# Fixed choice of the pooled time steps, decoupled from load order, with an earlier W2 transpose schedule

A Trainium2 kernel in raw Bass, reviewed for correctness before it was run.

## The reference

~~~python
import numpy as np
import jax
import jax.numpy as jnp
def _softmax(x, axis=-1):
    return jax.nn.softmax(x, axis=axis)
def _gelu(x):
    return jax.nn.gelu(x, approximate=True)
def _silu(x):
    return jax.nn.silu(x)
def _sigmoid(x):
    return jax.nn.sigmoid(x)
def _layernorm(x, axis=-1, eps=1e-05):
    m = jnp.mean(x, axis=axis, keepdims=True)
    v = jnp.var(x, axis=axis, keepdims=True)
    return (x - m) / jnp.sqrt(v + eps)
def _scatter_add(tgt, idx, src, axis=0):
    return tgt.at[idx].add(src)
def _segment_sum(src, seg, n):
    return jax.ops.segment_sum(src, seg, n)
kernel_name = 'mk_rec_standalone_d1_rec_r8_17ae1a'
def setup_inputs(seed: int=0):
    np.random.seed(seed)
    _w = jnp.asarray
    def _rec_inputs():
        import jax
        import jax.numpy as jnp
        _rk = jax.random.key(seed)
        r_x = -0.000104943 + 0.999951 * jax.random.normal(jax.random.fold_in(_rk, 1), (1024, 24, 1024), jnp.float32)
        return r_x
    r_x = _rec_inputs()
    def _L0_rec_setup():
        import jax, jax.numpy as jnp
        import numpy as np
        B = 1024
        T = 24
        S = 1024
        key = jax.random.key(seed)
        k1, k2, k3, k4, k5 = jax.random.split(key, 5)
        x = jax.random.normal(k1, (B, T, S), dtype=jnp.float32)
        W1 = jax.random.normal(k2, (S, T), dtype=jnp.float32) * (1.0 / np.sqrt(T))
        b1 = jax.random.normal(k3, (S,), dtype=jnp.float32) * 0.01
        W2 = jax.random.normal(k4, (S, S), dtype=jnp.float32) * (1.0 / np.sqrt(S))
        b2 = jax.random.normal(k5, (S,), dtype=jnp.float32) * 0.01
        return {'x': x, 'W1': W1, 'b1': b1, 'W2': W2, 'b2': b2}
    _L0_rec_all = _L0_rec_setup()
    _L0_rec_in = {k: v for k, v in _L0_rec_all.items() if k in ('W1', 'b1', 'W2', 'b2')}
    del _L0_rec_all
    return {'r_x': r_x, 'L0_rec_W1': _L0_rec_in['W1'], 'L0_rec_b1': _L0_rec_in['b1'], 'L0_rec_W2': _L0_rec_in['W2'], 'L0_rec_b2': _L0_rec_in['b2']}
def reference(r_x, L0_rec_W1, L0_rec_b1, L0_rec_W2, L0_rec_b2):
    import jax
    import jax.numpy as jnp
    def _L0_rec_ref(x, W1, b1, W2, b2):
        import jax, jax.numpy as jnp
        import numpy as np
        B = 1024
        T = 24
        S = 1024
        h = jax.nn.sigmoid(jnp.einsum('bts,st->bs', x, W1) + b1)
        return h @ W2.T + b2
    y = _L0_rec_ref(r_x, L0_rec_W1, L0_rec_b1, L0_rec_W2, L0_rec_b2)
    return y
_drawn_inputs = setup_inputs
def setup_inputs(seed=0):
    import zlib
    import numpy as np
    out = dict(_drawn_inputs(seed))
    spreads = {}
    factors = {'L0_rec_b1': 8.0, 'L0_rec_b2': 3.149}
    for name, (base, spread) in spreads.items():
        noise = np.random.default_rng([zlib.crc32(name.encode()), seed]).standard_normal(out[name].shape)
        drawn = base * np.exp(spread * noise) if base else spread * noise
        out[name] = jnp.asarray(drawn.astype(out[name].dtype))
    for name, factor in factors.items():
        out[name] = (out[name] * factor).astype(out[name].dtype)
    return out
~~~

## The kernel before

This version deadlocked:

~~~text
DeadlockException: Deadlock detected!
simulate(): machine quiescent with 53 timeline(s) still parked — deadlock:
  core 0 I-2774: parked on SemWait { wait: SyncWait { sync_type: semaphore, id: 121, ant_name: Some("unit_turned"), wait_mode: sem_ge_imm, wait_value: Some(37), wait_reg: None }, receive_overhead_ns: 11 }
  core 0 I-3815: parked on SemWait { wait: SyncWait { sync_type: semaphore, id: 118, ant_name: Some("w2_turned"), wait_mode: sem_ge_imm, wait_value: Some(8), wait_reg: None }, receive_overhead_ns: 8 }
  core 0 I-3817: parked on DeviceAcquire { device: Engine { engine: Activation, component: WAIT_STAGE }, role: OTHER, parts: DeviceParts { mask: 65535, mode: 0 } }
  core 0 I-3819: parked on DeviceAcquire { device: Engine { engine: Activation, component: WAIT_STAGE }, role: OTHER, parts: DeviceParts { mask: 65535, mode: 0 } }
  core 0 I-3821: parked on DeviceAcquire { device: Engine { engine: Activation, component: WAIT_STAGE }, role: OTHER, parts: DeviceParts { mask: 65535, mode: 0 } }
  core 0 I-3823: parked on DeviceAcquire { device: Engine { engine: Activation, component: WAIT_STAGE }, role: OTHER, parts: DeviceParts { mask: 65535, mode: 0 } }
  core 0 I-3825: parked on DeviceAcquire { device: Engine { engine: Activation, component: WAIT_STAGE }, role: OTHER, parts: DeviceParts { mask: 65535, mode: 0 } }
  core 0 I-3827: parked on DeviceAcquire { device: Engine { engine: Activation, component: WAIT_STAGE }, role: OTHER, parts: DeviceParts { mask: 65535, mode: 0 } }
[cut]
~~~

~~~python
from contextlib import ExitStack
import concourse.bass as bass
from concourse import mybir
F32 = mybir.dt.float32
F32R = mybir.dt.float32r
ALU = mybir.AluOpType
ACT = mybir.ActivationFunctionType
P = 128
BANK = 512
STAGES = (
    (0, 0, 4, (3, 10, 14, 18)),
    (0, 4, 4, (1, 6, 11, 16)),
    (1, 0, 3, (1, 6, 11, 16)),
    (1, 3, 3, (1, 6, 11, 16)),
    (1, 6, 2, (1, 6, 11, 16)),
)
NK = 4
def rec_kernel(nc, x, W1, b1, W2, b2, out):
    B, T, S = x.shape
    O = W2.shape[0]
    JT = BANK // P
    SC = S // P
    OH = O // BANK
    OUTS = JT * OH
    NS = len(STAGES)
    LAST = NS - 1
    CMAX = 4
    RING = 6
    NATS = 2
    XBANKS = 6
    assert (B, T, S, O) == (2 * BANK, 24, 1024, 1024) and OUTS == 8
    chunks = [s[2] for s in STAGES]
    units, plain = [], []
    for g, c0, n, pooled in STAGES:
        ts = [t for t in range(T) if t not in pooled]
        order = [("x", t, c) for t in ts[:-2] for c in range(n)]
        order += [("n", 0, c) for c in range(n)]
        order += [("x", t, c) for t in ts[-2:] for c in range(n)]
        units.append(order)
        plain.append(ts)
    first_unit = [sum(len(o) for o in units[:i]) for i in range(NS)]
    UNITS = sum(len(o) for o in units)
    first_h = [sum(chunks[:i]) for i in range(NS)]
    item_of, item_end = {}, []
    for i in range(NS):
        for t in plain[i]:
            item_of[i, t] = len(item_end)
            item_end.append(first_unit[i] + units[i].index(("x", t, chunks[i] - 1)))
    def chunk_end(i, c):
        return first_unit[i] + max(v for v, (_, _, cc) in enumerate(units[i]) if cc == c) + 1
    x_v = x.rearrange("(g j p) t s -> g p j t s", p=P, j=JT)
    out_v = out.rearrange("(g j p) o -> g p j o", p=P, j=JT)
    w2_v = W2.rearrange("(h j p) s -> h p j s", p=P, j=JT)
    with ExitStack() as ctx:
        def sb(name, shape, dt=F32):
            return ctx.enter_context(nc.sbuf_tensor(name, shape, dt))
        def sem(name):
            return ctx.enter_context(nc.semaphore(name))
        ring = sb("ring", [P, RING, JT, BANK])
        nat = sb("nat", [P, NATS, JT, BANK])
        nsum = sb("nsum", [P, JT, BANK])
        w_hi = sb("w_hi", [P, SC, O], F32R)
        w_lo = sb("w_lo", [P, SC, O], F32R)
        y = sb("y", [P, JT, O])
        acc = sb("acc", [P, CMAX, BANK])
        h = sb("h", [P, CMAX, BANK])
        h_hi = sb("h_hi", [P, CMAX, BANK], F32R)
        h_lo = sb("h_lo", [P, CMAX, BANK], F32R)
        w1all = sb("w1all", [P, NK, S])
        b2all = sb("b2all", [P, O])
        w1 = sb("w1", [P, SC * T])
        b1row = sb("b1row", [SC, P])
        b1col = sb("b1col", [P, SC])
        ident = sb("ident", [P, P])
        xbank = [ctx.enter_context(nc.psum_tensor(f"xbank{n}", [P, BANK], F32)) for n in range(XBANKS)]
        pbank = [ctx.enter_context(nc.psum_tensor(f"pbank{n}", [P, BANK], F32)) for n in range(2)]
        x_loaded = [sem(f"x_loaded{n}") for n in range(RING)]
        nat_loaded = [sem(f"nat_loaded{n}") for n in range(NATS)]
        w2_loaded = [sem(f"w2_loaded{n}") for n in range(3)]
        w1_loaded = sem("w1_loaded")
        b1_loaded = sem("b1_loaded")
        b2_loaded = sem("b2_loaded")
        ident_zeroed = sem("ident_zeroed")
        ident_ready = sem("ident_ready")
        set_turned = sem("set_turned")
        set_kept = sem("set_kept")
        w2_turned = sem("w2_turned")
        w_hi_ready = sem("w_hi_ready")
        w_lo_ready = sem("w_lo_ready")
        unit_turned = sem("unit_turned")
        unit_added = sem("unit_added")
        nat_weighed = sem("nat_weighed")
        nat_freed = sem("nat_freed")
        nsum_ready = sem("nsum_ready")
        h_ready = sem("h_ready")
        h_hi_ready = sem("h_hi_ready")
        h_lo_ready = sem("h_lo_ready")
        tail_hi = sem("tail_hi")
        tail_lo = sem("tail_lo")
        out_summed = sem("out_summed")
        part_kept = sem("part_kept")
        b2_added = sem("b2_added")
        y_added = sem("y_added")
        y_final = sem("y_final")
        group_stored = sem("group_stored")
        stored = sem("stored")
        block = ctx.enter_context(nc.Block())
        def out_half(n):
            j, oh = divmod(n, OH)
            return j, slice(oh * BANK, (oh + 1) * BANK)
        def w2_raw(n):
            if n == 0:
                return [y[:, j, :] for j in range(JT)]
            both = (h[:, :, :], nat[:, 1, :, :])
            return [both[j // 2][:, 2 * (j % 2):2 * (j % 2) + 2, :].rearrange("p a b -> p (a b)") for j in range(JT)]
        def product_steps(i):
            return OUTS * 3 * chunks[i - 1]
        def steps_due(i, v):
            lead, rest = 10, 3
            span = len(units[i]) - lead - rest
            return max(0, min(product_steps(i), -(-(v - lead + 1) * product_steps(i) // span)))
        def outs_due(i, v):
            return steps_due(i, v) // (3 * chunks[i - 1])
        W2_FROM, W2_EVERY = 16, 3
        SETS = {4 + q: q for q in range(1 + NK)}
        SETS.update({65 + 2 * q: 1 + NK + q for q in range(NK)})
        @block.sync
        def _(sp):
            done = [0] * NS
            m = 0
            for i, (g, c0, n, pooled) in enumerate(STAGES):
                cols = slice(c0 * P, (c0 + n) * P)
                for t in range(T):
                    if t in pooled:
                        if m == 1:
                            sp.wait_ge(w2_turned, SC)
                        if m >= NATS:
                            sp.wait_ge(nat_freed, m - NATS + 1)
                        sp.dma_start(nat[:, m % NATS, :, :n * P], x_v[g, :, :, t, cols]).then_inc(nat_loaded[m % NATS], 16)
                        m += 1
                    else:
                        q = item_of[i, t]
                        if q >= RING:
                            sp.wait_ge(unit_turned, item_end[q - RING] + 1)
                        sp.dma_start(ring[:, q % RING, :, :n * P], x_v[g, :, :, t, cols]).then_inc(x_loaded[q % RING], 16)
                    if i == 0 and t == 1:
                        sp.dma_start(h[:, :, :].rearrange("p (j a) b -> p j (a b)", j=2), w2_v[1][:, 0:2, :]).then_inc(w2_loaded[1], 16)
                        sp.dma_start(nat[:, 1, :, :].rearrange("p (j a) b -> p j (a b)", j=2), w2_v[1][:, 2:4, :]).then_inc(w2_loaded[2], 16)
                    if i == 0 and t == 4:
                        sp.dma_start(y[:, :, :], w2_v[0]).then_inc(w2_loaded[0], 16)
            for n in range(OUTS):
                j, cols = out_half(n)
                sp.wait_ge(y_final, n + 1)
                sp.dma_start(out_v[1][:, j, cols], y[:, j, cols]).then_inc(stored, 16)
            sp.wait_ge(stored, 16 * OUTS)
            sp.wait_ge(group_stored, 16 * JT)
        @block.tensor
        def _(pe):
            def turn_unit(i, v):
                u = first_unit[i] + v
                kind, t, c = units[i][v]
                if u >= XBANKS:
                    pe.wait_ge(unit_added, u + 1 - XBANKS)
                if kind == "x":
                    q = item_of[i, t]
                    if c == 0:
                        pe.wait_ge(x_loaded[q % RING], 16 * (q // RING + 1))
                    tile = ring[:, q % RING, :, c * P:(c + 1) * P]
                else:
                    if c == 0:
                        pe.wait_ge(nsum_ready, i + 1)
                    tile = nsum[:, :, c * P:(c + 1) * P]
                for j in range(JT):
                    mm = pe.transpose(xbank[u % XBANKS][:, j * P:(j + 1) * P], tile[:, j, :], ident[:, :])
                mm.then_inc(unit_turned, 1)
            def turn_set(q):
                if q >= 2:
                    pe.wait_ge(set_kept, q - 1)
                if q == 0:
                    pe.wait_ge(b1_loaded, 16)
                    pe.transpose(pbank[0][:, 0:SC], b1row[:, :], ident[0:SC, 0:SC]).then_inc(set_turned, 1)
                    return
                half, k = divmod(q - 1, NK)
                if q == 1:
                    pe.wait_ge(w1_loaded, 16)
                if q == 1 + NK:
                    pe.wait_ge(w_lo_ready, OH * SC)
                for a in range(4):
                    row = w1[:, bass.ds((half * 4 + a) * T + TS[k], 1)].to_broadcast([P, P])
                    mm = pe.transpose(pbank[q % 2][:, a * P:(a + 1) * P], row, ident[:, :])
                mm.then_inc(set_turned, 1)
            def turn_w2(m):
                n, c = 1 - m // SC, m % SC
                if m == 0:
                    pe.wait_ge(w2_loaded[1], 16)
                    pe.wait_ge(w2_loaded[2], 16)
                    pe.wait_ge(set_kept, 1 + NK)
                if m == SC:
                    pe.wait_ge(w2_loaded[0], 16)
                if m >= 2:
                    pe.wait_ge(w_lo_ready, m - 1)
                for j in range(JT):
                    mm = pe.transpose(pbank[m % 2][:, j * P:(j + 1) * P], w2_raw(n)[j][:, c * P:(c + 1) * P], ident[:, :])
                mm.then_inc(w2_turned, 1)
            def product_step(b, k):
                nch = chunks[b]
                n, r = divmod(k, 3 * nch)
                j, cols = out_half(n)
                if r == 0:
                    if n == 0:
                        pe.wait_ge(h_hi_ready, first_h[b] + nch)
                    if b == 0 and n == 0:
                        pe.wait_ge(set_kept, 1 + 2 * NK)
                        pe.wait_ge(w_lo_ready, OH * SC)
                    if n >= 2 and b % 2 == 0:
                        pe.wait_ge(part_kept, b // 2 * OUTS + n - 1)
                    if n >= 2 and b % 2 == 1:
                        pe.wait_ge(y_added, b // 2 * OUTS + n - 1)
                    if n < 2 and b > 0 and b % 2 == 0:
                        pe.wait_ge(y_added, (b // 2 - 1) * OUTS + OUTS - 1 + n)
                    if n < 2 and b % 2 == 1:
                        pe.wait_ge(part_kept, b // 2 * OUTS + OUTS - 1 + n)
                if n == 0 and r == 2 * nch:
                    pe.wait_ge(h_lo_ready, first_h[b] + nch)
                if r < 2 * nch:
                    c, a, w = r // 2, h_hi, (w_hi, w_lo)[r % 2]
                else:
                    c, a, w = r - 2 * nch, h_lo, w_hi
                mm = pe.matmul(pbank[n % 2][:, :], a[:, c, j * P:(j + 1) * P], w[:, STAGES[b][1] + c, cols],
                               start=r == 0, stop=r == 3 * nch - 1)
                if r == 3 * nch - 1:
                    mm.then_inc(out_summed, 1)
            TS = STAGES[1][3]
            pe.wait_ge(ident_ready, 1)
            for i in range(NS):
                for v in range(len(units[i])):
                    turn_unit(i, v)
                    if i == 0:
                        if v in SETS:
                            turn_set(SETS[v])
                        if v >= W2_FROM and (v - W2_FROM) % W2_EVERY == 0 and (v - W2_FROM) // W2_EVERY < OH * SC:
                            turn_w2((v - W2_FROM) // W2_EVERY)
                    else:
                        for k in range(steps_due(i, v - 1) if v else 0, steps_due(i, v)):
                            product_step(i - 1, k)
            def tail_bank(n):
                return pbank[n] if n < 2 else xbank[(UNITS + n - 2) % XBANKS]
            c_first = STAGES[LAST][1]
            for c in range(chunks[LAST]):
                for n in range(OUTS):
                    j, cols = out_half(n)
                    if c == 0:
                        pe.wait_ge(tail_lo, j + 1)
                        if n < 2:
                            pe.wait_ge(y_added, LAST // 2 * OUTS - 1 + n)
                        else:
                            pe.wait_ge(unit_added, UNITS - XBANKS + n - 2 + 1)
                    elif n == 0:
                        pe.wait_ge(tail_lo, JT + c)
                    for k, (a, w) in enumerate(((h_hi, w_hi), (h_hi, w_lo), (h_lo, w_hi))):
                        mm = pe.matmul(tail_bank(n)[:, :], a[:, c, j * P:(j + 1) * P], w[:, c_first + c, cols],
                                       start=c == 0 and k == 0, stop=c == chunks[LAST] - 1 and k == 2)
                    if c == chunks[LAST] - 1:
                        mm.then_inc(out_summed, 1)
        @block.vector
        def _(dve):
            def add_unit(i, v):
                u = first_unit[i] + v
                kind, t, c = units[i][v]
                n = chunks[i]
                dve.wait_ge(unit_turned, u + 1)
                if v < n:
                    if i > 0 and c < chunks[i - 1]:
                        dve.wait_ge(h_ready, first_h[i - 1] + c + 1)
                    nc.vector.tensor_scalar(acc[:, c, :], xbank[u % XBANKS][:, :], w1[:, bass.ds((STAGES[i][1] + c) * T + t, 1)],
                                            None, ALU.mult).then_inc(unit_added, 1)
                    return
                dve.wait_ge(unit_added, u - n + 1)
                if kind == "n":
                    nc.vector.tensor_tensor(acc[:, c, :], xbank[u % XBANKS][:, :], acc[:, c, :], ALU.add).then_inc(unit_added, 1)
                else:
                    nc.vector.scalar_tensor_tensor(out=acc[:, c, :], in0=xbank[u % XBANKS][:, :],
                                                   scalar=w1[:, bass.ds((STAGES[i][1] + c) * T + t, 1)],
                                                   in1=acc[:, c, :], op0=ALU.mult, op1=ALU.add).then_inc(unit_added, 1)
            def split_w2(m):
                n, c = 1 - m // SC, m % SC
                cols = slice(n * BANK, (n + 1) * BANK)
                dve.wait_ge(w_hi_ready, m + 1)
                nc.vector.tensor_tensor(w_lo[:, c, cols], pbank[m % 2][:, :], w_hi[:, c, cols].bitcast(F32),
                                        ALU.subtract).then_inc(w_lo_ready, 1)
            def add_out(b, n):
                j, cols = out_half(n)
                dve.wait_ge(out_summed, b * OUTS + n + 1)
                dve.wait_ge(b2_added, b // 2 * JT + j + 1)
                nc.vector.tensor_tensor(y[:, j, cols], pbank[n % 2][:, :], y[:, j, cols], ALU.add).then_inc(y_added, 1)
            dve.wait_ge(w1_loaded, 16)
            for i in range(NS):
                for v in range(len(units[i])):
                    add_unit(i, v)
                    if i == 0 and v >= W2_FROM + 2 and (v - W2_FROM - 2) % W2_EVERY == 0 and (v - W2_FROM - 2) // W2_EVERY < OH * SC:
                        split_w2((v - W2_FROM - 2) // W2_EVERY)
                    if i > 0 and (i - 1) % 2 == 1 and v >= 2:
                        for n in range(outs_due(i, v - 2), outs_due(i, v - 1)):
                            add_out(i - 1, n)
            for c in range(chunks[LAST]):
                pieces = [slice(j * P, (j + 1) * P) for j in range(JT)] if c == 0 else [slice(0, BANK)]
                for k, rows in enumerate(pieces):
                    at = c and JT + c - 1 or k
                    dve.wait_ge(h_ready, first_h[LAST] + at + 1)
                    nc.vector.tensor_copy(h_hi[:, c, rows], h[:, c, rows]).then_inc(tail_hi, 1)
                    dve.wait_ge(tail_hi, at + 1)
                    nc.vector.tensor_tensor(h_lo[:, c, rows], h[:, c, rows], h_hi[:, c, rows].bitcast(F32),
                                            ALU.subtract).then_inc(tail_lo, 1)
            for n in range(OUTS):
                j, cols = out_half(n)
                bank = pbank[n] if n < 2 else xbank[(UNITS + n - 2) % XBANKS]
                dve.wait_ge(out_summed, LAST * OUTS + n + 1)
                dve.wait_ge(y_added, LAST // 2 * OUTS)
                nc.vector.tensor_tensor(y[:, j, cols], bank[:, :], y[:, j, cols], ALU.add).then_inc(y_final, 1)
        @block.scalar
        def _(act):
            act.dma_start(w1[:, :].rearrange("p (c t) -> p c t", t=T),
                          W1.rearrange("(c p) t -> p c t", p=P)).then_inc(w1_loaded, 16)
            act.dma_start(b1row[:, :], b1.rearrange("(c p) -> c p", p=P)).then_inc(b1_loaded, 16)
            def keep_set(q):
                act.wait_ge(set_turned, q + 1)
                if q == 0:
                    nc.scalar.copy(b1col[:, :], pbank[0][:, 0:SC]).then_inc(set_kept, 1)
                    return
                half, k = divmod(q - 1, NK)
                nc.scalar.copy(w1all[:, k, half * BANK:(half + 1) * BANK], pbank[q % 2][:, :]).then_inc(set_kept, 1)
            for q in range(1 + NK):
                keep_set(q)
            act.dma_start(b2all[:, :], b2.partition_broadcast(P)).then_inc(b2_loaded, 16)
            for m in range(OH * SC):
                n, c = 1 - m // SC, m % SC
                act.wait_ge(w2_turned, m + 1)
                nc.scalar.copy(w_hi[:, c, n * BANK:(n + 1) * BANK], pbank[m % 2][:, :]).then_inc(w_hi_ready, 1)
            for q in range(1 + NK, 1 + 2 * NK):
                keep_set(q)
            def sigmoid(i, c, rows=slice(0, BANK)):
                nc.scalar.activation(h[:, c, rows], acc[:, c, rows], ACT.Sigmoid,
                                     bias=b1col[:, bass.ds(STAGES[i][1] + c, 1)]).then_inc(h_ready, 1)
            act.wait_ge(set_kept, 1)
            for i in range(NS):
                if i > 0 and (i - 1) % 2 == 0:
                    for n in range(OUTS):
                        j, cols = out_half(n)
                        if i == 3 and n == 0:
                            act.wait_ge(group_stored, 16 * JT)
                        act.wait_ge(out_summed, (i - 1) * OUTS + n + 1)
                        nc.scalar.copy(y[:, j, cols], pbank[n % 2][:, :]).then_inc(part_kept, 1)
                if i == 2:
                    for j in range(JT):
                        act.wait_ge(y_added, OH * (j + 1))
                        act.dma_start(out_v[0][:, j, :], y[:, j, :]).then_inc(group_stored, 16)
                if i > 0:
                    act.wait_ge(h_lo_ready, first_h[i])
                for c in range(chunks[i]):
                    act.wait_ge(unit_added, chunk_end(i, c))
                    if i == LAST and c == 0:
                        for j in range(JT):
                            sigmoid(i, c, slice(j * P, (j + 1) * P))
                    else:
                        sigmoid(i, c)
                if i < LAST:
                    act.wait_ge(out_summed, OUTS * i)
                    for c in range(chunks[i]):
                        act.wait_ge(h_ready, first_h[i] + c + 1)
                        nc.scalar.copy(h_hi[:, c, :], h[:, c, :]).then_inc(h_hi_ready, 1)
        @block.gpsimd
        def _(pool):
            nc.gpsimd.memset(ident[:, :], 0.0).then_inc(ident_zeroed, 1)
            pool.wait_ge(ident_zeroed, 1)
            nc.gpsimd.affine_select(out=ident[:, :], in_=ident[:, :], compare_op=ALU.not_equal, fill=1.0, base=0,
                                    pattern=[[-1, P]], channel_multiplier=1).then_inc(ident_ready, 1)
            def weighted_sum(i):
                g, c0, n, pooled = STAGES[i]
                ssum = nsum[:, :, :n * P]
                for k in range(NK):
                    m = i * NK + k
                    row = w1all[:, k, c0 * P:(c0 + n) * P].unsqueeze(1).to_broadcast([P, JT, n * P])
                    slot = nat[:, m % NATS, :, :n * P]
                    pool.wait_ge(nat_loaded[m % NATS], 16 * (m // NATS + 1))
                    if k == 0:
                        if i == 0:
                            pool.wait_ge(set_kept, 1 + NK)
                        else:
                            pool.wait_ge(unit_turned, first_unit[i] - 2 * chunks[i - 1])
                        if i == 1:
                            pool.wait_ge(set_kept, 1 + 2 * NK)
                        nc.gpsimd.tensor_tensor(ssum, slot, row, ALU.mult).then_inc(nat_freed, 1)
                    else:
                        nc.gpsimd.tensor_tensor(slot, slot, row, ALU.mult).then_inc(nat_weighed, 1)
                        pool.wait_ge(nat_weighed, i * (NK - 1) + k)
                        if k == 1:
                            pool.wait_ge(nat_freed, m)
                        add = nc.gpsimd.tensor_tensor(ssum, ssum, slot, ALU.add).then_inc(nat_freed, 1)
                        pool.wait_ge(nat_freed, m + 1)
                nc.gpsimd.nop().then_inc(nsum_ready, 1)
            def low_parts(i):
                for c in range(chunks[i]):
                    pool.wait_ge(h_hi_ready, first_h[i] + c + 1)
                    nc.gpsimd.tensor_tensor(h_lo[:, c, :], h[:, c, :], h_hi[:, c, :].bitcast(F32),
                                            ALU.subtract).then_inc(h_lo_ready, 1)
            def add_b2(g):
                pool.wait_ge(b2_loaded, 16)
                pool.wait_ge(part_kept, (g + 1) * OUTS)
                for j in range(JT):
                    nc.gpsimd.tensor_tensor(y[:, j, :], y[:, j, :], b2all[:, :], ALU.add).then_inc(b2_added, 1)
            for i in range(NS):
                weighted_sum(i)
                if i < LAST:
                    low_parts(i)
                if i in (1, 3):
                    add_b2(i // 2)
_INS = ["r_x", "L0_rec_W1", "L0_rec_b1", "L0_rec_W2", "L0_rec_b2"]
def kernel(**inputs):
    import numpy as np
    import concourse.bacc as bacc
    from concourse.bass_utils import run_bass_kernel_spmd as run
    nc = bacc.Bacc("TRN2", target_bir_lowering=False, num_devices=1)
    arrays, args = {}, []
    for name in _INS:
        a = np.ascontiguousarray(inputs[name])
        arrays[f"in_{name}"] = a
        args.append(nc.dram_tensor(f"in_{name}", a.shape, mybir.dt.from_np(a.dtype), kind="ExternalInput").ap())
    rows, cols = inputs["r_x"].shape[0], inputs["L0_rec_W2"].shape[0]
    args.append(nc.dram_tensor("out_y", (rows, cols), F32, kind="ExternalOutput").ap())
    rec_kernel(nc, *args)
    r = run(nc, [arrays], core_ids=[0])
    return r.results[0]["out_y"]
~~~

## The change

The kernel computes `sigmoid(einsum(x, W1) + b1) @ W2.T + b2`. Four of the 24 time steps are summed on GpSimd. The other 20 are transposed on TensorE and accumulated on VectorE. This revision makes the pooled steps t = 0..3 in every stage, so one set of broadcast W1 rows serves all stages. The tuples in `STAGES` now say only where in the load order the pooled loads fall. The W2 transposes start at unit 12 instead of 16, and stage 0's later pooled loads move back one place, so that the first W2 half is turned before its borrowed `nat` slot is needed.

~~~diff
--- before.py
+++ after.py
@@ -6,16 +6,16 @@
 ALU = mybir.AluOpType
 ACT = mybir.ActivationFunctionType
 P = 128
 BANK = 512
+NK = 4
 STAGES = (
-    (0, 0, 4, (3, 10, 14, 18)),
+    (0, 0, 4, (3, 11, 15, 19)),
     (0, 4, 4, (1, 6, 11, 16)),
     (1, 0, 3, (1, 6, 11, 16)),
     (1, 3, 3, (1, 6, 11, 16)),
     (1, 6, 2, (1, 6, 11, 16)),
 )
-NK = 4
 def rec_kernel(nc, x, W1, b1, W2, b2, out):
     B, T, S = x.shape
     O = W2.shape[0]
     JT = BANK // P
@@ -29,22 +29,21 @@
     NATS = 2
     XBANKS = 6
     assert (B, T, S, O) == (2 * BANK, 24, 1024, 1024) and OUTS == 8
     chunks = [s[2] for s in STAGES]
-    units, plain = [], []
-    for g, c0, n, pooled in STAGES:
-        ts = [t for t in range(T) if t not in pooled]
+    units = []
+    ts = list(range(NK, T))
+    for g, c0, n, places in STAGES:
         order = [("x", t, c) for t in ts[:-2] for c in range(n)]
         order += [("n", 0, c) for c in range(n)]
         order += [("x", t, c) for t in ts[-2:] for c in range(n)]
         units.append(order)
-        plain.append(ts)
     first_unit = [sum(len(o) for o in units[:i]) for i in range(NS)]
     UNITS = sum(len(o) for o in units)
     first_h = [sum(chunks[:i]) for i in range(NS)]
     item_of, item_end = {}, []
     for i in range(NS):
-        for t in plain[i]:
+        for t in ts:
             item_of[i, t] = len(item_end)
             item_end.append(first_unit[i] + units[i].index(("x", t, chunks[i] - 1)))
     def chunk_end(i, c):
         return first_unit[i] + max(v for v, (_, _, cc) in enumerate(units[i]) if cc == c) + 1
@@ -120,19 +119,20 @@
             span = len(units[i]) - lead - rest
             return max(0, min(product_steps(i), -(-(v - lead + 1) * product_steps(i) // span)))
         def outs_due(i, v):
             return steps_due(i, v) // (3 * chunks[i - 1])
-        W2_FROM, W2_EVERY = 16, 3
+        W2_FROM, W2_EVERY = 12, 3
         SETS = {4 + q: q for q in range(1 + NK)}
         SETS.update({65 + 2 * q: 1 + NK + q for q in range(NK)})
         @block.sync
         def _(sp):
-            done = [0] * NS
             m = 0
-            for i, (g, c0, n, pooled) in enumerate(STAGES):
+            for i, (g, c0, n, places) in enumerate(STAGES):
                 cols = slice(c0 * P, (c0 + n) * P)
-                for t in range(T):
-                    if t in pooled:
+                for at in range(T):
+                    before = sum(p < at for p in places)
+                    t = before if at in places else NK + at - before
+                    if at in places:
                         if m == 1:
                             sp.wait_ge(w2_turned, SC)
                         if m >= NATS:
                             sp.wait_ge(nat_freed, m - NATS + 1)
@@ -142,12 +142,12 @@
                         q = item_of[i, t]
                         if q >= RING:
                             sp.wait_ge(unit_turned, item_end[q - RING] + 1)
                         sp.dma_start(ring[:, q % RING, :, :n * P], x_v[g, :, :, t, cols]).then_inc(x_loaded[q % RING], 16)
-                    if i == 0 and t == 1:
+                    if i == 0 and at == 1:
                         sp.dma_start(h[:, :, :].rearrange("p (j a) b -> p j (a b)", j=2), w2_v[1][:, 0:2, :]).then_inc(w2_loaded[1], 16)
                         sp.dma_start(nat[:, 1, :, :].rearrange("p (j a) b -> p j (a b)", j=2), w2_v[1][:, 2:4, :]).then_inc(w2_loaded[2], 16)
-                    if i == 0 and t == 4:
+                    if i == 0 and at == 4:
                         sp.dma_start(y[:, :, :], w2_v[0]).then_inc(w2_loaded[0], 16)
             for n in range(OUTS):
                 j, cols = out_half(n)
                 sp.wait_ge(y_final, n + 1)
@@ -185,9 +185,9 @@
                     pe.wait_ge(w1_loaded, 16)
                 if q == 1 + NK:
                     pe.wait_ge(w_lo_ready, OH * SC)
                 for a in range(4):
-                    row = w1[:, bass.ds((half * 4 + a) * T + TS[k], 1)].to_broadcast([P, P])
+                    row = w1[:, bass.ds((half * 4 + a) * T + k, 1)].to_broadcast([P, P])
                     mm = pe.transpose(pbank[q % 2][:, a * P:(a + 1) * P], row, ident[:, :])
                 mm.then_inc(set_turned, 1)
             def turn_w2(m):
                 n, c = 1 - m // SC, m % SC
@@ -229,9 +229,8 @@
                 mm = pe.matmul(pbank[n % 2][:, :], a[:, c, j * P:(j + 1) * P], w[:, STAGES[b][1] + c, cols],
                                start=r == 0, stop=r == 3 * nch - 1)
                 if r == 3 * nch - 1:
                     mm.then_inc(out_summed, 1)
-            TS = STAGES[1][3]
             pe.wait_ge(ident_ready, 1)
             for i in range(NS):
                 for v in range(len(units[i])):
                     turn_unit(i, v)
@@ -374,9 +373,9 @@
             pool.wait_ge(ident_zeroed, 1)
             nc.gpsimd.affine_select(out=ident[:, :], in_=ident[:, :], compare_op=ALU.not_equal, fill=1.0, base=0,
                                     pattern=[[-1, P]], channel_multiplier=1).then_inc(ident_ready, 1)
             def weighted_sum(i):
-                g, c0, n, pooled = STAGES[i]
+                g, c0, n, places = STAGES[i]
                 ssum = nsum[:, :, :n * P]
                 for k in range(NK):
                     m = i * NK + k
                     row = w1all[:, k, c0 * P:(c0 + n) * P].unsqueeze(1).to_broadcast([P, JT, n * P])
~~~

## The check

The check is the build for the chip, then a run in the instruction-level simulator with its race detector on. The run must end, and the outputs must be finite and agree with the reference within bounds. The ways it can end:

A. it passes
B. a data race: two accesses to the same memory (SBUF, PSUM or DRAM) that nothing orders, a PSUM bank conflict among them
C. a semaphore race: a wait that different increments can meet, or an increment or clear that is not ordered with a wait and can change what the wait sees
D. deadlock or hang: instructions wait on each other for ever, whether the build finds the cycle, the simulator stops, or the run times out
E. NaN or inf turns up in an output or on the way
F. wrong values: finite, but they differ from the reference by more than the check allows
G. a read of memory that was never written or still holds another tile's data, or an access out of bounds
H. the build refuses the kernel: no space, an operand or instruction that the hardware rules do not allow, or a check of the builder such as low-precision accumulation
I. the chip stops the program with an error

## The review, before the run

The old stop comes first. At `m == 1`, SP waits `sp.wait_ge(w2_turned, SC)`, that is 8. In the old version the eighth W2 turn came after unit 37, while only items 0..8 (units 0..35) had been loaded.

Stage 0 now puts that load at place 11. The plain places before it are 0..2 and 4..10, ten items, so units 0..39 are loadable. With `W2_FROM, W2_EVERY = 12, 3` the eighth turn follows unit 33, in item 8. Item 9, the last before the wait, needs only `unit_turned` 16. This cycle is gone.

**The W2 chain.**
- `turn_w2(0)` at v=12 needs `set_kept` 5, and sets 0..4 are turned at v=4..8.
- `turn_w2(m)` needs `w_lo_ready` m-1, which DVE produces at v-4.
- The last turn is at v=57 and the last split at v=59. Set 5 at v=65 waits for `w_lo_ready` 16.
- ACT runs in the same order: sets 0..4, sixteen copies, sets 5..8.

**Pooled loads.**
- `nat_freed` rises by one per m, and the load for m waits for m-1, which frees slot m-2.
- Stage 0 needs `nat_freed` 1 at place 15 and 2 at place 19. Neither depends on later x items, so `nsum_ready` comes before the "n" units at v=72.
- In later stages the wait at place 11 needs `weighted_sum(i)` k=0. That sits behind `low_parts(i-1)` and sometimes `add_b2`, which need only the previous stage's units and products.

**Index mapping.**
- `t = before if at in places else NK + at - before` gives pooled t=0,1,2,3 and plain t=4..23 in order. This matches `item_of` over `ts`.
- `turn_set` reads column `k`, so `w1all[:, k]` holds W1[:, k], and slot k holds x at t=k. Stage 0 previously disagreed with `TS`; it now agrees.
- No use of `plain`, `pooled` or `TS` is left.

**Counts.**
- Units are 84, 84, 63, 63, 42, total 336.
- Product steps finish at v=len-4. DVE's `outs_due(i, v - 1)` therefore reaches 8 in stages 2 and 4.
- `out_summed` reaches 32 before the tail, `part_kept` 16, `y_added` 16, and `h_ready` 14+5.

**Buffers and banks.**
- `ring`: reload waits for `item_end[q - RING] + 1`, and PE waits for `x_loaded` on the slot's own semaphore.
- `xbank`: PE waits for `unit_added` u-5. The tail reuses the banks by the same rule.
- `pbank`: set, W2 and product uses are separated by `set_kept`, `w_lo_ready`, `part_kept` and `y_added`. At b=2, n=0 needs `y_added` 7, at b=3 `part_kept` 15, in the tail 15 and 16. Each bank has one open accumulation group.
- `nsum`: rewriting waits for `first_unit[i] - 2 * chunks[i - 1]`, just past the last "n" unit.
- `acc`: the next stage's first write waits for `h_ready`; each later add waits for `unit_added` of the same chunk.
- `h`, `h_hi`, `h_lo`: ACT waits for `h_lo_ready` and `out_summed` before rewriting. DVE's tail writes follow its own `out_summed` 32 wait.
- `y`: raw W2, copy, b2, add and store are chained by `w2_turned`, `part_kept`, `b2_added`, `y_added` and `group_stored`.
- `w1all`: stage 0 reads the first half while ACT writes the second, so the bytes are disjoint. Stage 1 waits for `set_kept` 9.

**Space, build and numerics.** SBUF comes to 210,720 bytes per partition, below the roughly 208 KiB that the Trainium skill's SBUF page gives as usable. PSUM uses all eight banks. The instruction forms are those that already built. The three-term F32R product keeps accuracy near fp32, and every tile is written before it is read.

Least trusted: the stages after unit 36, which the earlier run never reached, above all the stage 2 and 4 handoffs between PE, DVE and Pool over `pbank` and `y`. A DVE add is due one unit after PE completes the output. PE reuses that bank at least three units later, so no cycle closes.

A 0.84, B 0.04, C 0.02, D 0.04, E 0.01, F 0.03, G 0.01, H 0.01, I 0.00.

Forecast: A.

## The result

The version passed the check.

## Why

**The old cycle, counted.** In stage 0 of the old version, SP put `sp.wait_ge(w2_turned, SC)` before the pooled load at t=10. Nine plain items, t=0..2 and 4..9, came before it, which is units 0..35.

PE came to `turn_unit` for unit 36 first, and to the eighth `turn_w2` only after unit 37 (16 + 3·7). SP stood at the wait for 8 and had not issued the load of item 9. PE stood at unit 36 and waited for that load.

The tool text agrees. One instruction was parked on `unit_turned` with `wait_value: Some(37)`, which is DVE's wait for unit 36. Another was parked on `w2_turned` with `wait_value: Some(8)`, the count that SP's wait and ACT's wait for its eighth W2 copy both use.

**Why it is gone.** `(3, 11, 15, 19)` puts ten plain items before the wait, so units 0..39 can be turned. `W2_FROM, W2_EVERY = 12, 3` puts the eighth turn after unit 33. By count, either edit alone would open the cycle: turn 37 against units 0..39, or turn 33 against units 0..35. Neither was run alone.

**The earlier W2 start.** `turn_w2(0)` at unit 12 needs `pe.wait_ge(set_kept, 1 + NK)`, and the five sets are turned at units 4..8. DVE's split moves with it, because it uses the same constant at `W2_FROM + 2`. The last turn is at unit 57, the last split at 59, and set 5 at 65. A start at unit 7 or earlier would have made PE wait for sets that it turns later in its own order.

**Slot sharing.** The first-turned W2 half lies in `h` and `nat[:, 1]`. The count of 8 on `w2_turned` means that all eight of its turns, four transposes each, are complete before SP overwrites the slot. ACT writes `h` only after its own loop of sixteen W2 copies.

**Weights against steps.** The old version took `w1all` from `TS = STAGES[1][3]`, that is (1, 6, 11, 16), while stage 0 pooled x at 3, 10, 14, 18. Had it run on, stage 0 would have multiplied those steps by other steps' weights. The deadlock came first, so that is not run.

Now `t = before if at in places else NK + at - before` gives 0, 1, 2, 3 at the places of every stage and 4..23 in order elsewhere. `turn_set` reads column `k`. Dropping `- before` would have sent t past 23 and shifted plain steps away from `item_of`.

**Later stages.** `pbank` passes between PE, ACT and DVE through `part_kept` and `y_added`. In stages 2 and 4 DVE's add falls due one unit after PE ends the output. PE takes the same bank again a whole output later, so it has already turned the unit DVE needs. The waits on `nat_freed` depend only on work that precedes them.

**What is not settled.** The pass confirms that the run ended, the race detector was satisfied and the values agreed. It does not show how much slack each later handoff has, nor which of the two schedule edits was needed.

## On a chip

A simulator pass leaves open whether the chip's real timing and its float32r matmuls give the same result; no chip run is shown. One place that could differ is safe by the code: the Trainium skill's PSUM page says an increment on a trailing nop does not signal completion, but `pool.wait_ge(nat_freed, m + 1)` stands before `nc.gpsimd.nop().then_inc(nsum_ready, 1)`.

## The review in hindsight

The review was right, and the deciding step was a count: "Stage 0 now puts that load at place 11", with ten plain items before it, against an eighth W2 turn after unit 33. It first rebuilt the old stop from the same quantities, so the count rested on a known failure. It then followed the moved constant into the sets, the splits and the ACT order, and checked the new index formula at both ends.

Two things were left thin. It did not say that, by count, either schedule edit alone would open the cycle. It also noted that stage 0 "previously disagreed with `TS`" without adding that this was a second fault, one of wrong values, hidden behind the deadlock. Its least trusted place, the stages that the earlier run never reached, was well chosen, since the earlier run gave no evidence about them.

## What to carry to other kernels

When a load borrows a buffer and waits for a count from another engine, count how far that engine can get on the loads issued before the wait, and compare that with the point at which the count is reached. A deadlock can hide other faults behind it, so after mending one, check the values and the later stages as if they had never run. When a table of indices feeds both the data loads and the weights, check that both sides take the same index in every stage.
